# A change to a kernel

A Trainium2 kernel in raw Bass. Each change is traced through the code before it is run; then its result is given, and at the end why.

## The inputs

The reference program's inputs, by name, type and shape:

~~~text
x: float32 [8, 100, 512]
ctx_1024: float32 [8, 722, 512]
mask_BxS2_bk0: bool [8, 722]
g_xattn: float32 [2]
g_ffn: float32 [2]
L0_xattn_ln_x_g: float32 [512]
L0_xattn_ln_x_b: float32 [512]
L0_xattn_ln_l_g: float32 [512]
L0_xattn_ln_l_b: float32 [512]
L0_xattn_Wq: float32 [512, 1024]
L0_xattn_Wkv: float32 [512, 2048]
L0_xattn_Wout: float32 [1024, 512]
L0_xattn_ln_o_g: float32 [512]
L0_xattn_ln_o_b: float32 [512]
L0_ffn_router_w: float32 [512, 4]
L0_ffn_router_b: float32 [4]
L0_ffn_w1: float32 [4, 512, 2048]
L0_ffn_w3: float32 [4, 512, 2048]
L0_ffn_w2: float32 [4, 2048, 512]
L1_xattn_Wq: float32 [512, 512]
L1_xattn_bq: float32 [512]
L1_xattn_Wk: float32 [512, 512]
L1_xattn_bk: float32 [512]
L1_xattn_Wv: float32 [512, 512]
L1_xattn_bv: float32 [512]
L1_xattn_Wo: float32 [512, 512]
L1_xattn_bo: float32 [512]
L1_ffn_Wg: float32 [8, 512]
L1_ffn_W1: float32 [8, 1024, 512]
L1_ffn_W2: float32 [8, 1024, 512]
L1_ffn_W3: float32 [8, 512, 1024]
~~~

## The kernel

This version passes the check below. Parts that the changes do not touch are left out, as marked.

~~~python
import concourse.bass as bass
from concourse import mybir
from contextlib import ExitStack, contextmanager
F32 = mybir.dt.float32
F32R = mybir.dt.float32r
U8 = mybir.dt.uint8
ALU = mybir.AluOpType
ACT = mybir.ActivationFunctionType
AX = mybir.AxisListType
class Chain:
    def __init__(self, eng, sem):
        self.eng, self.sem, self.base, self.n = eng, sem, 1, 0
    def link(self, ins):
        self.n += 1
        ins.then_inc(self.sem, 1)
        self.eng.wait_ge(self.sem, self.base + self.n)
# ... lines 17 to 23 left out
        self.base, self.n = start + per * turns, 0
class RoutingAhead:
    def __init__(self, nc, name, ctx, x_shape, router_t, bias, logits):
        B, M, D = x_shape
        P = 128
        KD, E = D // P, router_t.shape[1]
        self.router_t, self.bias, self.experts = router_t, bias, E
        self.loads = 1 if bias is None else 2
        self.loaded, self.stored = (nc.alloc_semaphore(f"{name}_ahead_{n}") for n in ("loaded", "stored"))
        self.logits = logits[:, 0:B * E].rearrange("p (b e) -> p b e", e=E)
# ... lines 34 to 37 left out
    def load(self, eng):
        E = self.experts
        eng.dma_start(self.r_t[:, :, :], self.router_t.rearrange("(k p) e -> p k e", p=128), allow_slow_non_contiguous=True).then_inc(self.loaded, 16)
        if self.bias is not None:
            eng.dma_start(self.r_bias[:, :], self.bias.rearrange("(a e) -> a e", a=1).to_broadcast([128, E])).then_inc(self.loaded, 16)
def perceiver_attention(nc, ctx_rows, x_in, keep_mask, ln_x_g, ln_x_b, ln_l_g, ln_l_b, wq, wkv, wout,
                        ln_o_g, ln_o_b, gate, x_out, ahead):
    B, M, D = x_in.shape
    N = ctx_rows.shape[1]
    P = 128
# ... lines 48 to 64 left out
    BANK = 512
    PART = [(0, BANK), (BANK, KEYS - BANK)]
    NEED = [sum(1 for t in range(CT) if KCOLS[t] < c + n) for c, n in PART]
    HB = B // 2
# ... lines 69 to 73 left out
    HM = HB * M
    with ExitStack() as ctx:
        def sb(name, shape, dt=F32, where=ctx):
            return where.enter_context(nc.sbuf_tensor("a_" + name, shape, dt))
        def ps(name, shape):
            return ctx.enter_context(nc.psum_tensor("a_" + name, shape, F32))
        def sem(name):
            return nc.alloc_semaphore("a_" + name)
# ... lines 82 to 156 left out
        const_done = sem("const_done")
# ... lines 158 to 201 left out
        routed = sem("routed")
# ... lines 203 to 286 left out
        def _(sp):
# ... lines 288 to 291 left out
            def load_mask(b):
                sp.dma_start(mask_u8[0:M, :], keep_mask[b, :].rearrange("(a n) -> a n", a=1).to_broadcast([M, N])).then_inc(mask_loaded, 16)
            def load_latents(b):
                for dst, src in ((kvin_hi, lt_dram_hi), (kvin_lo, lt_dram_lo)):
                    for first, end, at in ((0, M, N),) if b % 2 == 0 else ((0, HD, KEYS - HD), (HD, M, N)):
                        sp.dma_start(dst[b % 2][:, :, at:at + end - first].bitcast(F32), src[b, :, :, first:end]).then_inc(lt_loaded, 16)
# ... lines 298 to 303 left out
            def store_queries(h):
                for dst, src in ((q_dram_hi, qs_hi), (q_dram_lo, qs_lo)):
                    sp.dma_start(dst[HB * h:HB * h + HB].rearrange("b p h m -> p b h m"), src[:, :, :, :].bitcast(F32)).then_inc(q_stored, 16)
# ... lines 307 to 309 left out
            for h in range(2):
                sp.dma_start(lat[0:M, HB * h:HB * h + HB, :], x_in[HB * h:HB * h + HB].rearrange("b p d -> p b d")).then_inc(l_loaded[h], 16)
# ... lines 312 to 315 left out
            for t, src in ((gain_x, ln_x_g), (bias_x, ln_x_b)):
                sp.dma_start(t[:, :], src.rearrange("(a n) -> a n", a=1).to_broadcast([P, D])).then_inc(x_gain_loaded, 16)
            for n in range(KD):
                load_weights(n)
            for t, src in ((gain_o, ln_o_g), (bias_o, ln_o_b)):
                sp.dma_start(t[:, :], src.rearrange("(a n) -> a n", a=1).to_broadcast([P, D])).then_inc(o_gain_loaded, 16)
            sp.dma_start(tanh_g[:, :], gate.to_broadcast([P, 1])).then_inc(o_gain_loaded, 16)
            ahead.load(sp)
            load_mask(0)
            sp.dma_start(res[0:M, :], x_in[0, :, :]).then_inc(res_loaded, 16)
# ... lines 326 to 348 left out
            for b in range(B):
# ... lines 350 to 361 left out
                if b:
                    sp.wait_ge(x_done, b)
                    sp.dma_start(x_out[b - 1, :, :], tail[0:M, :]).then_inc(x_stored, 16)
                    sp.dma_start(res[0:M, :], x_in[b, :, :]).then_inc(res_loaded, 16)
# ... lines 366 to 373 left out
            sp.dma_start(x_out[B - 1, :, :], tail[0:M, :]).then_inc(x_stored, 16)
# ... lines 375 to 378 left out
        def _(pool):
            pool.sem_inc(pool_chain, 1)
            own = Chain(pool, pool_chain)
            nc.gpsimd.memset(ident[:, :], 0.0).then_inc(const_done, 1)
            nc.gpsimd.memset(mean_var[:, :, :], 1.0).then_inc(const_done, 1)
            nc.gpsimd.memset(eps[:, :], EPS).then_inc(const_done, 1)
            nc.gpsimd.memset(probs[:, :, :], 0.0).then_inc(const_done, 1)
            nc.gpsimd.memset(mask_add[:, :], 0.0).then_inc(const_done, 1)
            pool.wait_ge(const_done, 1)
            nc.gpsimd.affine_select(out=ident[:, :], in_=ident[:, :], compare_op=ALU.not_equal, fill=1.0, base=0,
                                    pattern=[[-1, P]], channel_multiplier=1).then_inc(const_done, 1)
            def scale(p):
                for t in range(CT):
# ... lines 392 to 395 left out
                    nc.gpsimd.tensor_tensor(row, row, bias_x[0:n, :], ALU.add).then_inc(scaled_done, 1)
# ... lines 397 to 402 left out
            def add_bias(b):
                pool.wait_ge(res_loaded, 16 * (b + 1))
                nc.gpsimd.tensor_tensor(res[0:M, :], res[0:M, :], bias_o[0:M, :], ALU.add).then_inc(res_done, 1)
# ... lines 406 to 410 left out
        def _(act):
            act.wait_ge(const_done, 5)
# ... lines 413 to 455 left out
            def move_next(b):
                act.wait_ge(xt_ready, b + 1)
                if b:
                    act.wait_ge(routed, b)
# ... lines 460 to 531 left out
        def _(pe):
# ... lines 533 to 650 left out
            def route_next(b):
# ... lines 652 to 663 left out
                ins.then_inc(routed, 1)
# ... lines 665 to 673 left out
            pe.wait_ge(const_done, 6)
            for u in range(2 * KD):
                h, k = divmod(u, KD)
                pe.wait_ge(l_norm_done, HB * (h + 1))
# ... lines 678 to 743 left out
        def _(dve):
# ... lines 745 to 763 left out
            def normalise(tiles):
                for t in tiles:
                    n = CROWS[t]
                    nc.vector.tensor_scalar(rows[0:n, t, :], rows[0:n, t, :], mean_var[0:n, t, 0:1], rstd[0:n, t:t + 1],
                                            ALU.subtract, ALU.mult).then_inc(norm_done, 1)
# ... lines 769 to 774 left out
            def mask(i):
                dve.wait_ge(mask_loaded, 16 * (i + 1))
                nc.vector.tensor_scalar(mask_add[0:M, 0:N], mask_u8[0:M, :], 1.0, FAR, ALU.subtract, ALU.mult).then_inc(mask_done, 1)
                dve.wait_ge(mask_done, i + 1)
            def queries(u):
# ... lines 780 to 782 left out
                nc.vector.scalar_tensor_tensor(qs_lo[:, :, m, :], src, SCALE, qs_hi[:, :, m, :].bitcast(F32), ALU.mult, ALU.subtract).then_inc(q_lo_done, 1)
# ... lines 784 to 788 left out
            def maximum(n, x):
# ... lines 790 to 792 left out
                nc.vector.tensor_tensor_reduce(out=probs[0:M, x, 0:KEYS], in0=s_ps[0:M, x, 0:KEYS], in1=mask_add[0:M, :], scale=-1.0,
                                               scalar=3.0e38, op0=ALU.add, op1=ALU.min, accum_out=neg_max[0:M, x:x + 1]).then_inc(max_done, 1)
            def divide(n, x):
                dve.wait_ge(exp_done, 2 * n + x + 1)
                own.link(nc.vector.reciprocal(row_inv[0:M, x:x + 1], row_sum[0:M, x:x + 1]))
                nc.vector.tensor_scalar(probs[0:M, x, 0:KEYS], probs[0:M, x, 0:KEYS], row_inv[0:M, x:x + 1], None, ALU.mult).then_inc(p_done, 1)
# ... lines 799 to 823 left out
            def finish(i):
# ... lines 825 to 829 left out
                nc.vector.scalar_tensor_tensor(tail[0:M, :], tail[0:M, :], rstd[0:M, OUT:OUT + 1], res[0:M, :], ALU.mult, ALU.add).then_inc(x_done, 1)
# ... lines 831 to 836 left out
            def normalise_next(b):
                if b < B - 1:
                    dve.wait_ge(x_stored, 16 * b + 16)
                nc.vector.tensor_scalar(normal_of(b), tail[0:M, :], mean_var[0:M, NEXT_IN, 0:1], rstd[0:M, NEXT_IN:NEXT_IN + 1],
                                        ALU.subtract, ALU.mult).then_inc(xn_done, 1)
            def keep_logits(b):
                dve.wait_ge(routed, b + 1)
                if b == 0:
                    dve.wait_ge(ahead.loaded, 16 * ahead.loads)
                nc.vector.tensor_tensor(ahead.logits[0:M, b, :], route_bank(b)[0:M, 0:ahead.experts], ahead.r_bias[0:M, :], ALU.add).then_inc(route_sem(b), 1)
# ... lines 847 to 850 left out
            def low_latents(h):
                for k in range(KD):
                    dve.wait_ge(lt_hi_done, KD * h + k + 1)
                    at = (slice(0, P), k, slice(HM * h, HM * h + HM))
                    nc.vector.tensor_tensor(lt_lo[at], lat_t[at], lt_hi[at].bitcast(F32), ALU.subtract).then_inc(lt_lo_done, 1)
            for b in range(B):
                dve.wait_ge(l_loaded[b // HB], 16)
# ... lines 858 to 865 left out
            nc.vector.tensor_tensor(l_var[0:M, :], l_var[0:M, :], l_rstd[0:M, :], ALU.mult).then_inc(l_var_done, 1)
# ... lines 867 to 869 left out
            for b in range(B):
                nc.vector.tensor_scalar(lat[0:M, b, :], lat[0:M, b, :], l_mean_var[0:M, b, 0:1], l_rstd[0:M, b:b + 1],
                                        ALU.subtract, ALU.mult).then_inc(l_norm_done, 1)
            dve.wait_ge(const_done, 2)
# ... lines 874 to 895 left out
            for t in (gain_o, bias_o):
                nc.vector.tensor_scalar(t[:, :], t[:, :], tanh_g[:, 0:1], None, ALU.mult).then_inc(o_gain_done, 1)
            dve.wait_ge(const_done, 5)
            for i in range(B):
                for hp in range(PAIRS):
# ... lines 901 to 941 left out
                    for kind, *at in extras(i, hp):
                        if kind == "in":
                            prepare(*at)
# ... lines 945 to 963 left out
    nc.tensor.matmul(out, left_hi, right_lo, start=False, stop=False)
    return nc.tensor.matmul(out, left_lo, right_hi, start=False, stop=stop)
TOP = 2
def slots(tokens, experts):
    n = (TOP * tokens - experts) // 128 + experts
    return n + n % 2
# ... lines 970 to 975 stand in the diff
        KD, FG = D // P, HIDDEN // E
        def sb(n, shape, dt=F32, where=ctx):
            return where.enter_context(nc.sbuf_tensor(f"{name}_{n}", shape, dt))
        self.wab_hi = sb("wab_hi", [P, E, KD, 2 * FG], F32R)
        with ExitStack() as early:
            self.wab_raw = sb("wab_raw", [P, E, KD, 2 * FG], where=early)
# ... lines 982 to 984 left out
            self.at_row = sb("at_row", [P, B * TOP, P], F32R, where=front)
            self.in_slot = sb("in_slot", [P, B * TOP, 2, slots(tokens, E)], F32R, where=front)
        self.y_got = self.x_res = None
        if last:
            with ExitStack() as back:
                self.y_got = sb("y_got", [P, B, TOP, D], where=back)
# ... lines 991 to 997 stand in the diff
    PAD = B // 2
    KD = D // P
    E = routing.experts
    FG = HIDDEN // E
    FC = FG // P
    G = pieces.shape[0]
    PIECES = pieces.shape[1]
# ... lines 1005 to 1007 left out
    CORE, TAIL = core, SLOTS - core
    RING = 4
    BANK = 512
    DIRECT = min(core, LAST)
# ... lines 1012 to 1018 left out
    with ExitStack() as ctx:
        def sb(n, shape, dt=F32, where=ctx):
            return where.enter_context(nc.sbuf_tensor(f"{name}_{n}", shape, dt))
        def sem(n):
            return nc.alloc_semaphore(f"{name}_{n}")
        if tensors is None:
            tensors = ExpertTensors(nc, name, ctx, B, T, D, E, core, x_out is not None)
        wab_hi, wab_lo, x_hi, x_lo = tensors.wab_hi, tensors.wab_lo, tensors.x_hi, tensors.x_lo
        at_row, in_slot, y_got, x_res = tensors.at_row, tensors.in_slot, tensors.y_got, tensors.x_res
        logits = routing.logits
        wy_hi = sb("wy_hi", [P, E, FC, D], F32R)
        wy_lo = sb("wy_lo", [P, E, FC, D], F32R)
        y_acc = sb("y_acc", [P, CORE, D])
        raw = sb("raw", [P, RING, D])
        h_sb = sb("h_sb", [P, 2, FG])
        ident = sb("ident", [P, P])
        expert = sb("expert", [1, SLOTS + 1], U32)
# ... lines 1036 to 1042 stand in the diff
        free = [tensors.scratch[:, :]]
        def cut(*dims):
            n = 1
            for d in dims:
                n *= d
            piece, free[0] = free[0][:, 0:n], free[0][:, n:]
            if len(dims) == 2:
# ... lines 1050 to 1054 left out
        sums = [cut(PAD + B, E) for _ in range(4)]
        pos = cut(B, E)
        above, equal = (cut(B, E, E) for _ in range(2))
        before, starts_of = (cut(E, E) for _ in range(2))
        pos_f, offset = (cut(B, TOP) for _ in range(2))
        earlier = cut(P)
# ... lines 1061 to 1072 left out
        banks = ctx.enter_context(nc.psum_tensor(f"{name}_banks", [P, 8, BANK], F32))
# ... lines 1074 to 1079 left out
        y_scattered = sem("y_scattered") if handed is None else handed.scattered
# ... lines 1081 to 1083 left out
        const_done = sem("const_done")
# ... lines 1085 to 1156 left out
        def _(sp):
            for n in range(0, DIRECT, 2):
                sp.dma_start(y_acc[:, n:n + 2, :], pieces[0, n:n + 2, :, :].rearrange("c p d -> p c d")).then_inc(direct_loaded[n // 2], 16)
            def load(q, n):
                g, c = divmod(n, PIECES)
                if in_place(n):
                    if c == NEAR:
                        sp.wait_ge(h_ready[q], SIZE[q] * g)
                    if (c - NEAR) % PAIR == 0:
                        to = tensors.wab_raw[:, :, :, :].rearrange("p e k f -> p (e k f)")[:, BANK * c:BANK * (c + PAIR)].rearrange("p (c d) -> p c d", d=D)
                        sp.dma_start(to, pieces[g, c:c + PAIR, :, :].rearrange("c p d -> p c d")).then_inc(place_loaded[(c - NEAR) // PAIR][q], 16)
# ... lines 1168 to 1174 left out
                sp.dma_start(raw[:, slot % RING, :], pieces[g, c, :, :]).then_inc(raw_loaded[slot % RING][q], 16)
            sp.dma_start(tanh_g[:, :], gate.to_broadcast([P, 1])).then_inc(c_loaded, 16)
            def load_again():
                if x_out is not None:
                    sp.dma_start(x_res[0:M, :, :], x_in.rearrange("b p d -> p b d")).then_inc(x_again, 16)
# ... lines 1180 to 1225 left out
            for b in range(B):
                sp.wait_ge(x_done, b + 1)
                for at, first, end in ((0, 0, M - TURN), (M - TURN, M - TURN, M)) if b % 2 == 0 else ((TURN, 0, M - TURN), (0, M - TURN, M)):
                    sp.dma_start(x_out[b, at:at + end - first, :], x_res[first:end, b, :]).then_inc(x_stored, 16)
# ... lines 1230 to 1232 left out
        def _(pool):
            for q in range(2):
                pool.sem_inc(wlo_pool[q], LOW0)
            nc.gpsimd.memset(before, 1.0).then_inc(const_done, 1)
            nc.gpsimd.memset(earlier, 1.0).then_inc(const_done, 1)
            nc.gpsimd.memset(ones, 1.0).then_inc(const_done, 1)
            pool.wait_ge(const_done, 3)
            nc.gpsimd.affine_select(out=before, in_=before, compare_op=ALU.is_gt, fill=0.0, base=0,
                                    pattern=[[1, E], [-1, E]], channel_multiplier=0).then_inc(const_done, 1)
            nc.gpsimd.affine_select(out=earlier, in_=earlier, compare_op=ALU.is_gt, fill=0.0, base=0,
                                    pattern=[[1, P]], channel_multiplier=-1).then_inc(const_done, 1)
            for n in range(4):
                nc.gpsimd.memset(sums[n][:, 0:PAD, :], 0.0).then_inc(const_done, 1)
            nc.gpsimd.memset(table[:, :], 0.0).then_inc(const_done, 1)
            nc.gpsimd.memset(ident[:, :], 0.0).then_inc(const_done, 1)
            pool.wait_ge(const_done, 11)
            nc.gpsimd.affine_select(out=ident[:, :], in_=ident[:, :], compare_op=ALU.not_equal, fill=1.0, base=0,
                                    pattern=[[-1, P]], channel_multiplier=1).then_inc(const_done, 1)
# ... lines 1251 to 1257 left out
            def gather_rows(q):
                for s in range(SIZE[q]):
# ... lines 1260 to 1262 left out
                    nc.gpsimd.indirect_dma_start(y_acc[:, s, :], None, routing.xn_dram[:, :],
                                                 bass.IndirectOffsetOnAxis(ap=rows_at[:, 0, n:n + 1], axis=0)).then_inc(rows_loaded[n], 16)
# ... lines 1265 to 1284 left out
            if handed is not None:
                pool.sem_inc(handed.tail_done, 1)
        @block.scalar
        def _(act):
# ... lines 1289 to 1303 left out
            def group(q, g, turning):
                for s in range(SIZE[q]):
# ... lines 1306 to 1309 left out
                    nc.scalar.activation(h_sb[:, s % 2, :], banks[:, H + s % 2, 0:FG], ACT.Silu).then_inc(s_done[q], 1)
# ... lines 1311 to 1322 left out
            nc.scalar.activation(p_exp[0:M, :, :], p_exp[0:M, :, :], ACT.Exp).then_inc(exp_done, 1)
            act.wait_ge(c_loaded, 16)
            nc.scalar.activation(tanh_g[:, :], tanh_g[:, :], ACT.Tanh).then_inc(tanh_done, 1)
            act.wait_ge(const_done, 11)
# ... lines 1327 to 1346 left out
        def _(pe):
            pe.wait_ge(const_done, 5)
            nc.tensor.matmul(banks[:, CONST, 0:P], ones, earlier, start=True, stop=True)
            nc.tensor.matmul(banks[:, CONST, P:P + 1], earlier, ones[:, 0:1], start=True, stop=True).then_inc(iota_ready, 1)
            pe.wait_ge(chosen_done, 1)
            flat = "p b e -> p (b e)"
            nc.tensor.matmul(banks[:, POS, B * E:2 * B * E], ones[0:M, :], chosen[0:M, :, :].rearrange(flat), start=True, stop=True).then_inc(count_ready, 1)
            nc.tensor.matmul(banks[0:M, POS, 0:B * E], earlier[0:M, 0:M], chosen[0:M, :, :].rearrange(flat), start=True, stop=True).then_inc(count_ready, 1)
# ... lines 1355 to 1367 left out
            pe.wait_ge(const_done, 12)
# ... lines 1369 to 1394 left out
            def first_group(q, turning, experts):
                size = SIZE[q]
                with pe.Fori(0, 1):
# ... lines 1398 to 1400 left out
                    for s in range(size):
                        if turning:
                            pe.wait_ge(xlo_done[q], s + 1)
                        pe.wait_ge(wlo_dve[q], LOW0 + PER + PER * experts[s])
# ... lines 1405 to 1414 left out
            def other_groups(q, experts):
                size = SIZE[q]
                with pe.Fori(0, G - 2) as i:
                    g = i + 1
                    for s in range(size):
                        pe.wait_ge(wlo_pool[q], LOW0 + POOL_FIRST + PER + PIECES * i + PER * experts[s])
# ... lines 1421 to 1429 left out
                with pe.Fori(G - 2, G - 1) as i:
                    g = i + 1
                    for s in range(size):
                        pe.wait_ge(wlo_pool[q], LOW0 + POOL_FIRST + PER + PIECES * i + PER * experts[s])
                        hidden(q, g, s, experts[s])
# ... lines 1435 to 1439 left out
                        if s >= lead:
                            project(q, g, s - lead, experts[s - lead])
                    turn_hidden(q, g, size - 1)
                    for s in range(size - lead, size):
                        project(q, g, s, experts[s])
# ... lines 1445 to 1457 left out
        def _(dve):
            dve.sem_inc(chain, 1)
            for q in range(2):
                dve.sem_inc(h_done[q], H0)
                dve.sem_inc(lo_done[q], LO0)
                dve.sem_inc(add_done[q], ADD0)
# ... lines 1464 to 1477 stand in the diff
            dve.wait_ge(iota_ready, 1)
            own.link(nc.vector.tensor_copy(iota, banks[:, CONST, 0:P]))
            nc.vector.tensor_scalar(slot_at, iota[:, 0:SLOTS + 1], float(P), None, ALU.mult)
            nc.vector.tensor_scalar(row_at, iota, -float(P), None, ALU.add)
            own.link(nc.vector.tensor_copy(token, banks[:, CONST, P:P + 1]))
            nc.vector.tensor_scalar(unused_at, slot_at[:, 0:SLOTS], token[:, 0:1], float(1 + TOP * T), ALU.add, ALU.add)
            own.link(nc.vector.tensor_scalar(token_of[0:M, :], iota[0:M, 0:B], float(M), token[0:M, 0:1], ALU.mult, ALU.add))
            for k in range(TOP):
                ins = nc.vector.tensor_scalar(pair_of[0:M, :, k], token_of[0:M, :], float(TOP), float(k + 1), ALU.mult, ALU.add)
            own.link(ins)
            dve.wait_ge(const_done, 9)
            dve.wait_ge(count_ready, 2)
            each = slice(PAD, PAD + B)
            own.link(nc.vector.tensor_copy(sums[0][:, each, :], banks[:, POS, B * E:2 * B * E].rearrange("p (b e) -> p b e", e=E)))
            for n, d in enumerate((1, 2, 4)):
                own.link(nc.vector.tensor_tensor(sums[n + 1][:, each, :], sums[n][:, each, :], sums[n][:, PAD - d:PAD - d + B, :], ALU.add))
            total = sums[3][:, PAD + B - 1, :]
            own.link(nc.vector.tensor_tensor(filled, total.unsqueeze(2).to_broadcast([P, E, TILES]),
                                             slot_at[:, 0:TILES].unsqueeze(1).to_broadcast([P, E, TILES]), ALU.is_gt))
            own.link(nc.vector.tensor_reduce(count, filled, axis=AX.X, op=ALU.add))
            own.link(nc.vector.tensor_tensor(starts_of, before, count.unsqueeze(1).to_broadcast([P, E, E]), ALU.mult))
            own.link(nc.vector.tensor_reduce(start, starts_of, axis=AX.X, op=ALU.add))
            own.link(nc.vector.tensor_tensor(end, start, count, ALU.add))
            own.link(nc.vector.tensor_tensor(passed, iota[:, 0:SLOTS].unsqueeze(2).to_broadcast([P, SLOTS, E]), end.unsqueeze(1).to_broadcast([P, SLOTS, E]), ALU.is_ge))
            own.link(nc.vector.tensor_reduce(expert_f, passed, axis=AX.X, op=ALU.add))
            nc.vector.tensor_scalar(expert[:, 0:SLOTS], expert_f[0:1, :], float(E - 1), None, ALU.min).then_inc(expert_done, 1)
            own.link(nc.vector.tensor_tensor(pos[0:M, :, :], banks[0:M, POS, 0:B * E].rearrange("p (b e) -> p b e", e=E),
                                             sums[3][0:M, PAD - 1:PAD - 1 + B, :], ALU.add))
            own.link(nc.vector.scalar_tensor_tensor(pos[0:M, :, :], start[0:M, :].unsqueeze(1).to_broadcast([M, B, E]), float(P),
                                                    pos[0:M, :, :], ALU.mult, ALU.add))
            for k in range(TOP):
                own.link(nc.vector.scalar_tensor_tensor(work[0:M, :, :], rank[0:M, :, :], float(k), pos[0:M, :, :], ALU.is_equal, ALU.mult))
                own.link(nc.vector.tensor_reduce(pos_f[0:M, :, k], work[0:M, :, :], axis=AX.X, op=ALU.add))
# ... lines 1511 to 1523 left out
            for n in range(TOP):
                i = slice(B * n, B * n + B)
                nc.vector.tensor_tensor(at_row[0:M, i, :], row_at[0:M, :].unsqueeze(1).to_broadcast(ROWS),
                                        passing[:, i].unsqueeze(2).to_broadcast(ROWS), ALU.is_equal).then_inc(at_row_done, 1)
# ... lines 1528 to 1535 left out
            nc.vector.tensor_copy(rows_at[:, 0, :], banks[:, CONST, 0:SLOTS]).then_inc(rows_done, 1)
# ... lines 1537 to 1548 left out
            def add(q, g, s):
                n = SIZE[q] * g + s
                dve.wait_ge(y_ready[q], n + 1)
                if g == 0:
                    nc.vector.tensor_copy(y_acc[:, s, :], banks[:, Y + s % 4, :]).then_inc(add_done[q], 1)
                else:
                    dve.wait_ge(add_done[q], ADD0 + n - SIZE[q] + 1)
                    nc.vector.tensor_tensor(y_acc[:, s, :], y_acc[:, s, :], banks[:, Y + s % 4, :], ALU.add).then_inc(add_done[q], 1)
            def group(q, g, turning):
                size = SIZE[q]
                for s in range(size):
                    n = size * g + s
                    dve.wait_ge(s_done[q], n + 1)
                    nc.vector.tensor_tensor(h_sb[:, s % 2, :], h_sb[:, s % 2, :], banks[:, H + s % 2, FG:2 * FG], ALU.mult).then_inc(h_done[q], 1)
# ... lines 1563 to 1614 left out
class ContextAhead:
    def __init__(self, nc, ctx, over, tokens, ctx_pieces, wk_t, wv_t):
        self.ctx_pieces, self.wk_t, self.wv_t = ctx_pieces, wk_t, wv_t
        KD, P, self.width = ctx_pieces.shape[1:]
        W = wk_t.shape[2]
        PIECE = KD * self.width
        def sb(n, shape, dt=F32, where=ctx):
            return where.enter_context(nc.sbuf_tensor("ahead_" + n, shape, dt))
# ... lines 1623 to 1656 left out
    def load_part(self, eng, c, part):
        KD = self.ctx_pieces.shape[1]
# ... lines 1659 to 1665 left out
class SumsAhead:
    RING = 4
    def __init__(self, nc, ctx, x_in, y_pairs, core):
        B, M, D = x_in.shape
        P = 128
        self.core, self.x_in, self.y_pairs, self.M = core, x_in, y_pairs, M
        self.y_got = ctx.enter_context(nc.sbuf_tensor("sums_y_got", [P, self.RING, TOP, D], F32))
        self.x_mid = ctx.enter_context(nc.sbuf_tensor("sums_x_mid", [P, B, D], F32))
        self.y_more = ctx.enter_context(nc.sbuf_tensor("sums_y_more", [P, B - self.RING, TOP, D], F32))
# ... lines 1675 to 1679 left out
    def load_stream(self, eng):
        R = self.RING
        for h in range(2):
            for p in PARTS:
                eng.dma_start(self.x_mid[p, R * h:R * h + R, :], self.x_in[R * h:R * h + R, p, :].rearrange("b p d -> p b d")).then_inc(self.x_loaded[h], 16)
    def load_half(self, eng, h):
        M = self.M
        for b in range(self.RING * h, self.RING * h + self.RING):
# ... lines 1688 to 1694 stand in the diff
    HD = D // H
    KD = D // P
    QH = P // HD
    HH = H // 2
    T = B * M
    HT = T // 2
    HB = B // 2
    BJ = ahead.width // QH
    J = BJ // B
    BANK = 512
    RING = sums.RING
    EPS = 1e-5
    SCALE = HD ** -0.5
    with ExitStack() as ctx:
        def sb(n, shape, dt=F32, where=ctx):
            return where.enter_context(nc.sbuf_tensor("g_" + n, shape, dt))
        def sem(n):
            return nc.alloc_semaphore("g_" + n)
        with ExitStack() as early:
            first_lo = sb("first_lo", [P, RING, TOP, D], F32R, where=early)
        sb("sums", [P, (RING * TOP + B) * D])
        y_got, x_mid, sums_of, x_loaded, y_loaded = sums.y_got, sums.x_mid, sums.of, sums.x_loaded, sums.y_loaded
# ... lines 1717 to 1725 left out
        s_max = sb("s_max", [P, 2, 2, HH])
        s_sum = sb("s_sum", [P, 2, 2, HH])
        tanh_g = sb("tanh_g", [P, 1])
        eps = sb("eps", [P, 1])
        ident = sb("ident", [P, P])
        stats = sb("stats", [P, B, 6])
# ... lines 1732 to 1737 stand in the diff
        q_late = ahead.flat[2][:, 0:KD * HT].rearrange("p (k t) -> p k t", t=HT)
        q_t = [[*(ahead.rest_x[:, HT * k:HT * k + HT] for k in range(KD - 1)), ahead.rest_w[:, 0:HT]], [q_late[:, k, :] for k in range(KD)]]
        probs = ahead.flat[2][:, KD * T:KD * T + 2 * H * J].rearrange("p (u n) -> p u n", u=2)
        probs_t = [t[:, 0:H * M] for t in ahead.last]
        x_next = [t[:, KD * T:KD * T + HB * D].rearrange("p (b d) -> p b d", d=D) for t in ahead.flat[0:2]]
        room = [t[:, :, :].rearrange("p k n -> p (k n)") for t in (ahead.wk, ahead.wv)]
        fits = room[0].shape[1] // (KD * M)
        next_t = [room[b // fits][:, KD * M * (b % fits):KD * M * (b % fits + 1)].rearrange("p (k q) -> p k q", q=M) for b in range(B)]
        v_nat = y_got[:, :, :, :].rearrange("p u k d -> p (u k) d")
        banks = ctx.enter_context(nc.psum_tensor("g_banks", [P, 8, BANK], F32))
        S, VN, TP, O, Y = 0, 4, 4, 6, 7
# ... lines 1749 to 1752 left out
        const_done = sem("const_done")
# ... lines 1754 to 1784 left out
        out_ready = sem("out_ready")
        x_done = sem("x_done")
        x_stored = sem("x_stored")
        next_var = sem("next_var")
        next_std = sem("next_std")
        next_norm = sem("next_norm")
        next_turned = sem("next_turned")
        next_moved = sem("next_moved")
        routed = sem("routed")
        chain = sem("chain")
        ROUTED = 3
        GROUPS = ((0, 1, 2, 3), (4, 5), (6, 7))
        bank_use = {}
        for kind, n in (("k", 0), ("v", 0), *(("x", b) for b in range(HB)), ("k", 1), ("v", 1), *(("q", m) for m in range(KD)),
                        ("k", 2), ("v", 2), *(("x", b) for b in range(HB, B)), *(("q", m) for m in range(KD, 2 * KD)),
                        ("k", 3), ("v", 3)):
            bank_use[kind, n] = len(bank_use)
        BANK_USES = len(bank_use) // 4
        assert len(bank_use) % 4 == 0
        def fill_bank(*key):
            return banks[:, bank_use[key] % 4, :]
        def fill_free(*key):
            return bank_free[bank_use[key] % 4]
        def s_banks(n):
            return banks[0:M, S + 2 * (n % 2):S + 2 * (n % 2) + 2, :]
        block = ctx.enter_context(nc.Block())
        @block.sync
        def _(sp):
            sp.dma_start(bias[:, :, :], bias_qkv).then_inc(bias_loaded, 16)
            sp.wait_ge(sums.tail_done, 1)
            sp.wait_ge(sums.scattered, 16 * sums.core)
            sums.load_half(sp, 0)
            sp.dma_start(wq_raw[:, :, :], wq_t).then_inc(wq_loaded, 16)
            ahead.load_piece(sp, 1)
            sums.load_half(sp, 1)
# ... lines 1820 to 1822 left out
            sp.dma_start(wo_raw[:, :, :], wo_t).then_inc(wo_loaded, 16)
            sp.dma_start(tanh_g[:, :], gate.to_broadcast([P, 1])).then_inc(c_loaded, 16)
            sp.dma_start(bo_b[0:M, :], bo.rearrange("(a n) -> a n", a=1).to_broadcast([M, D])).then_inc(c_loaded, 16)
            routing.load(sp)
            def store_normal(group):
                for b in group:
                    sp.wait_ge(next_norm, b + 1)
                    sp.dma_start(routing.xn_dram[M * b:M * b + M, :], x_next[b // HB][0:M, b % HB, :]).then_inc(routing.stored, 16)
            for b in range(B):
                sp.wait_ge(x_done, b + 1)
                sp.dma_start(x_out[b, :, :], x_mid[0:M, b, :]).then_inc(x_stored, 16)
                if b == 5:
                    store_normal(GROUPS[0])
                if b == 6:
                    store_normal(GROUPS[1])
            store_normal(GROUPS[2])
            sp.wait_ge(x_stored, 16 * B)
            sp.wait_ge(routing.stored, 16 * B)
        @block.gpsimd
        def _(pool):
            nc.gpsimd.memset(ident[:, :], 0.0).then_inc(const_done, 1)
            nc.gpsimd.memset(eps[:, :], EPS).then_inc(const_done, 1)
            pool.wait_ge(const_done, 2)
# ... lines 1846 to 1851 stand in the diff
                nc.gpsimd.tensor_tensor(x_mid[0:M, b, :], x_mid[0:M, b, :], bo_b[0:M, :], ALU.add).then_inc(base_done, 1)
        @block.scalar
        def _(act):
            act.wait_ge(bias_loaded, 16)
            nc.scalar.activation(q_bias[:, :], bias[:, 0, :], ACT.Copy, scale=SCALE).then_inc(q_bias_done, 1)
            def move_keys(c):
                act.wait_ge(kv_ready, 2 * c + 1)
                for r in range(QH):
                    p = slice(HD * r, HD * r + HD)
# ... lines 1861 to 1866 left out
            def deviations(h):
                act.wait_ge(var_done, h + 1)
                b = slice(HB * h, HB * h + HB)
# ... lines 1870 to 1885 left out
            act.wait_ge(const_done, 2)
# ... lines 1887 to 1903 left out
            def element(b):
# ... lines 1905 to 1907 left out
                nc.scalar.activation(v_nat[0:J, b, :], banks[0:J, VN + b % 4, :], ACT.Copy).then_inc(vn_done, 1)
# ... lines 1909 to 1911 left out
            def move_t(n, r):
# ... lines 1913 to 1915 left out
                nc.scalar.activation(probs_t[n % 2][0:J, 4 * M * r:4 * M * r + 4 * M], banks[0:J, TP + r % 2, 0:4 * M], ACT.Copy).then_inc(t_done, 1)
# ... lines 1917 to 1920 left out
            def move_next(b):
                act.wait_ge(next_turned, b + 1)
                nc.scalar.activation(next_t[b], banks[:, b % 3, :].rearrange("p (k q) -> p k q", q=P)[:, :, 0:M], ACT.Copy).then_inc(next_moved, 1)
# ... lines 1924 to 1952 left out
        def _(pe):
# ... lines 1954 to 1988 left out
            pe.wait_ge(const_done, 3)
# ... lines 1990 to 2005 left out
            def scores(n):
                if n >= 2:
                    pe.wait_ge(sub_done, n - 1)
                for c in range(KD):
                    at = QH * J * (c % 2)
# ... lines 2011 to 2019 left out
            def attend(n):
# ... lines 2021 to 2023 left out
                for h in range(H):
                    p, c = HD * (h % QH), M * (h // QH)
                    ins = nc.tensor.matmul(banks[p:p + HD, O, c:c + M], v_nat[0:J, n, HD * h:HD * h + HD], probs_t[n % 2][0:J, M * h:M * h + M],
                                           start=True, stop=True)
                ins.then_inc(o_ready, 1)
            def project(n):
# ... lines 2030 to 2034 left out
                t = slice(M * n, M * n + M)
                for k in range(KD):
                    ins = three(nc, banks[0:M, Y, :], xn_hi[:, k, t], xn_lo[:, k, t], wo_hi[:, k, :], wo_lo[:, k, :], k == 0, k == KD - 1)
                ins.then_inc(out_ready, 1)
            def turn_next(b):
# ... lines 2040 to 2043 left out
                for k in range(KD):
                    ins = nc.tensor.transpose(banks[:, b % 3, P * k:P * k + M], x_next[b // HB][0:M, b % HB, P * k:P * k + P], ident[0:M, 0:M])
                ins.then_inc(next_turned, 1)
            def route_next(b):
                if b == 0:
                    pe.wait_ge(routing.loaded, 16 * routing.loads)
                pe.wait_ge(next_moved, b + 1)
                E = routing.experts
                for k in range(KD):
                    ins = nc.tensor.matmul(banks[0:M, ROUTED, E * b:E * b + E], next_t[b][:, k, :], routing.r_t[:, k, :], start=(k == 0), stop=(k == KD - 1))
                ins.then_inc(routed, 1)
            def route_group(g):
                for n, b in enumerate(GROUPS[g]):
                    turn_next(b)
                    if n:
                        route_next(b - 1)
                route_next(GROUPS[g][-1])
            for n in range(4):
                pe.wait_ge(bank_free[n], BANK_USES)
            for b in range(4):
                element(b)
            scores(0)
            for b in range(4, B):
                element(b)
# ... lines 2068 to 2086 left out
        def _(dve):
            dve.sem_inc(chain, 1)
            own = Chain(dve, chain)
            def combine(b):
# ... lines 2091 to 2093 left out
                for k in range(TOP):
                    own.link(nc.vector.scalar_tensor_tensor(x_mid[0:M, b, :], sums_of(b)[:, k, :], gates[0:M, b, k:k + 1], x_mid[0:M, b, :],
# ... lines 2096 to 2102 left out
            def normalise(h):
# ... lines 2104 to 2106 left out
                for b in range(b0, b0 + HB):
                    nc.vector.tensor_scalar(x_norm[h][0:M, b - b0, :], x_mid[0:M, b, :], mean_var[0:M, b, 0:1], rstd[0:M, b:b + 1],
                                            ALU.subtract, ALU.mult).then_inc(norm_done, 1)
# ... lines 2110 to 2122 left out
            for b in range(HB):
                low_query_weights(b)
                low_tokens(b)
            for b in range(HB, B):
# ... lines 2127 to 2131 left out
            for b in range(HB, B):
                low_tokens(b)
            def rows(t, n):
                return t[0:M, n % 2, :, :].unsqueeze(3).to_broadcast([M, 2, HH, J])
            def lower(n):
                s = s_banks(n)[:, :, 0:HH * J].rearrange("p r (h j) -> p r h j", j=J)
                dve.wait_ge(s_ready, n + 1)
                own.link(nc.vector.tensor_reduce(s_max[0:M, n % 2, :, :], s, axis=AX.X, op=ALU.max))
# ... lines 2140 to 2142 left out
            def divide(n):
# ... lines 2144 to 2146 left out
                own.link(nc.vector.tensor_reduce(total, p, axis=AX.X, op=ALU.add))
                own.link(nc.vector.reciprocal(total, total))
                nc.vector.tensor_tensor(p, p, rows(s_sum, n), ALU.mult).then_inc(p_done, 1)
            def finish(n):
                dve.wait_ge(out_ready, n + 1)
                dve.wait_ge(base_done, n + 1)
                nc.vector.scalar_tensor_tensor(x_mid[0:M, n, :], banks[0:M, Y, :], tanh_g[0:M, 0:1], x_mid[0:M, n, :],
                                               ALU.mult, ALU.add).then_inc(x_done, 1)
            def low_output(n):
                dve.wait_ge(ohi_done, n + 1)
# ... lines 2157 to 2162 stand in the diff
                ins = nc.vector.bn_aggr(mean_var[0:M, b, :], stats[0:M, b, :])
                if any(b == group[-1] for group in GROUPS):
                    ins.then_inc(next_var, 1)
            def next_normal(g):
                group = GROUPS[g]
                at = slice(group[0], group[-1] + 1)
                dve.wait_ge(next_std, g + 1)
                own.link(nc.vector.reciprocal(rstd[0:M, at], std[0:M, at]))
                for b in group:
                    nc.vector.tensor_scalar(x_next[b // HB][0:M, b % HB, :], x_mid[0:M, b, :], mean_var[0:M, b, 0:1], rstd[0:M, b:b + 1],
                                            ALU.subtract, ALU.mult).then_inc(next_norm, 1)
# ... lines 2174 to 2179 left out
                nc.vector.tensor_tensor(wo_lo[:, k, :], wo_raw[:, k, :], wo_hi[:, k, :].bitcast(F32), ALU.subtract).then_inc(wo_lo_done, 1)
            dve.wait_ge(tanh_done, 1)
            nc.vector.tensor_scalar(bo_b[0:M, :], bo_b[0:M, :], tanh_g[0:M, 0:1], None, ALU.mult).then_inc(bo_done, 1)
            for n in range(B):
                if n + 2 < B:
                    lower(n + 2)
                    divide(n + 2)
                if n == 6:
                    next_normal(0)
                if n:
                    finish(n - 1)
                low_output(n)
                if n:
# ... lines 2193 to 2203 stand in the diff
                    g_wq_t, g_wk_t, g_wv_t, g_wo_t, g_bias, g_bo, g_ctx,
                    m_wg_t, f_pieces, m_pieces, out):
    B, M, D = x.shape
    P = 128
    x1, x3 = (nc.dram_tensor(f"x_after_{n}", x.shape, F32, kind="Internal").ap() for n in (1, 3))
    y1, y2 = (nc.dram_tensor(f"y_{n}", [1 + TOP * B * M + P * slots(B * M, w.shape[1]), D], F32, kind="Internal").ap()
              for n, w in enumerate((f_router_w, m_wg_t)))
    with ExitStack() as ctx:
        logits = ctx.enter_context(nc.sbuf_tensor("logits", [P, B * m_wg_t.shape[1]], F32))
# ... lines 2213 to 2218 stand in the diff
        least = -(-B * M * TOP // P)
        even = m_wg_t.shape[1] * -(-B * M * TOP // m_wg_t.shape[1] // P)
        with nc.cleanup_on_exit(), ExitStack() as held:
            with ExitStack() as early:
                tensors = ExpertTensors(nc, "f", early, B, B * M, D, f_router_b.shape[0], least + least % 2, False)
            ahead = ContextAhead(nc, held, (tensors.wab_hi, tensors.wab_lo, tensors.x_hi, tensors.x_lo), B * M, g_ctx, g_wk_t, g_wv_t)
# ... lines 2225 to 2234 stand in the diff
        "L0_ffn_router_w", "L0_ffn_router_b",
        "g_wq_t", "g_wk_t", "g_wv_t", "g_wo_t", "g_bias_qkv", "L1_xattn_bo", "g_ctx",
        "m_wg_t", "f_pieces", "m_pieces"]
def weight_pieces(np, w_a, w_b, w_y):
    E, D, F = w_a.shape
    P = 128
    KD, FG = D // P, HIDDEN // E
    G, FC = F // FG, FG // P
    ab = np.stack([np.asarray(w).reshape(E, KD, P, G, FG) for w in (w_a, w_b)], axis=4)
    ab = ab.transpose(3, 2, 0, 1, 4, 5).reshape(G, P, -1, D).transpose(0, 2, 1, 3)
    y = np.asarray(w_y).reshape(E, G, FC, P, D).transpose(1, 0, 2, 3, 4).reshape(G, E * FC, P, D)
    return np.ascontiguousarray(np.concatenate([ab, y], axis=1))
def context_pieces(np, rows, heads, together):
    B, N, D = rows.shape
    P = 128
    J, C = N // heads, heads // together
    a = rows[:, 0:J * heads, :].reshape(B, J, C, together, D // P, P)
    return np.ascontiguousarray(a.transpose(2, 4, 5, 3, 0, 1).reshape(C, D // P, P, together * B * J))
def kernel(**inputs):
# ... lines 2254 to 2259 left out
    inputs["f_pieces"] = weight_pieces(_np, inputs["L0_ffn_w1"], inputs["L0_ffn_w3"], inputs["L0_ffn_w2"])
    inputs["m_pieces"] = weight_pieces(_np, *(_np.swapaxes(_np.asarray(inputs["L1_ffn_" + w]), 1, 2) for w in ("W1", "W2", "W3")))
    for n in "qkvo":
        inputs[f"g_w{n}_t"] = _np.asarray(inputs["L1_xattn_W" + n]).T.reshape(4, 128, 512).transpose(1, 0, 2)
    inputs["g_bias_qkv"] = _np.stack([_np.asarray(inputs["L1_xattn_b" + n]).reshape(-1, 128).T for n in "qkv"], axis=1)
    inputs["m_wg_t"] = _np.asarray(inputs["L1_ffn_Wg"]).T
    inputs["g_ctx"] = context_pieces(_np, _np.asarray(inputs["ctx_1024"]), 16, 4)
    rolled = _np.array(inputs["x"])
    rolled[1::2] = _np.roll(rolled[1::2], -TURN, axis=1)
# ... lines 2269 to 2272 left out
        args.append(nc.dram_tensor(name, a.shape, _mybir.dt.from_np(a.dtype), kind="ExternalInput").ap())
# ... lines 2274 to 2277 left out
~~~

## The check

Each version is built for the chip and then run in the instruction-level simulator with its race detector on. The run must end, and the outputs must be finite and agree with the reference within bounds. A version can fail by a data race, a semaphore race, a deadlock, NaN or inf, wrong values, a read of memory that it has not written, or a refusal by the build. The simulator fills memory that was never written with NaN and refuses most reads of bytes that still belong to an earlier tile.

## Change 1, to the kernel above

~~~diff
--- before.py
+++ after.py
@@ -970,6 +970,15 @@
 HIDDEN = 1024
 TURN = 36
 PARTS = (slice(0, 96), slice(96, 100))
+def order_experts(nc, own, logits, above, equal, before, rank):
+    M, B, E = logits.shape
+    other = logits.unsqueeze(2).to_broadcast([M, B, E, E])
+    this = logits.unsqueeze(3).to_broadcast([M, B, E, E])
+    nc.vector.tensor_tensor(above, other, this, ALU.is_gt)
+    own.link(nc.vector.tensor_tensor(equal, other, this, ALU.is_equal))
+    own.link(nc.vector.tensor_tensor(equal, equal, before.unsqueeze(1).to_broadcast([M, B, E, E]), ALU.mult))
+    own.link(nc.vector.tensor_tensor(above, above, equal, ALU.add))
+    return nc.vector.tensor_reduce(rank, above, axis=AX.X, op=ALU.add)
 class ExpertTensors:
     def __init__(self, nc, name, ctx, B, tokens, D, E, core, last):
         P = 128
@@ -991,7 +1000,7 @@
                 self.x_res = sb("x_res", [P, B, D], where=back)
         self.x_hi = sb("x_hi", [P, core, KD, P], F32R)
         self.x_lo = sb("x_lo", [P, core, KD, P], F32R)
-def gated_experts(nc, name, x_in, routing, pieces, gate, gates, y_pairs, x_out, core, tensors=None, ahead=None, handed=None):
+def gated_experts(nc, name, x_in, routing, pieces, gate, gates, ranks, y_pairs, x_out, core, tensors=None, ahead=None, handed=None):
     B, M, D = x_in.shape
     P = 128
     T = B * M
@@ -1036,7 +1045,9 @@
         rows_at = sb("rows_at", [P, 2, SLOTS], U32)
         tanh_g = sb("tanh_g", [P, 1])
         table = sb("table", [1, 2])
-        p_exp, rank, work = (sb(n, [P, B, E]) for n in ("p_exp", "rank", "work"))
+        both_ranks = [ranks[:, B * E * n:B * E * n + B * E].rearrange("p (b e) -> p b e", e=E) for n in range(2 if x_out is None else 1)]
+        rank, p_exp = both_ranks if x_out is None else (both_ranks[0], sb("p_exp", [P, B, E]))
+        work = sb("work", [P, B, E])
         l_max, p_sum = (sb(n, [P, B]) for n in ("l_max", "p_sum"))
         ht_hi = sb("ht_hi", [P, CORE, FC, P], F32R)
         ht_lo = sb("ht_lo", [P, CORE, FC, P], F32R)
@@ -1464,14 +1475,9 @@
                 dve.sem_inc(wlo_dve[q], LOW0)
             own = Chain(dve, chain)
             dve.wait_ge(const_done, 4)
-            other = logits[0:M, :, :].unsqueeze(2).to_broadcast([M, B, E, E])
-            this = logits[0:M, :, :].unsqueeze(3).to_broadcast([M, B, E, E])
             picked = chosen[0:M, :, :]
-            nc.vector.tensor_tensor(above[0:M, :, :, :], other, this, ALU.is_gt)
-            own.link(nc.vector.tensor_tensor(equal[0:M, :, :, :], other, this, ALU.is_equal))
-            own.link(nc.vector.tensor_tensor(equal[0:M, :, :, :], equal[0:M, :, :, :], before[0:M, :, :].unsqueeze(1).to_broadcast([M, B, E, E]), ALU.mult))
-            own.link(nc.vector.tensor_tensor(above[0:M, :, :, :], above[0:M, :, :, :], equal[0:M, :, :, :], ALU.add))
-            own.link(nc.vector.tensor_reduce(rank[0:M, :, :], above[0:M, :, :, :], axis=AX.X, op=ALU.add))
+            if x_out is None:
+                own.link(order_experts(nc, own, logits[0:M, :, :], above[0:M, :, :, :], equal[0:M, :, :, :], before[0:M, :, :], rank[0:M, :, :]))
             nc.vector.tensor_scalar(picked, rank[0:M, :, :], TOP - 0.5, None, ALU.is_lt).then_inc(chosen_done, 1)
             own.link(nc.vector.tensor_reduce(l_max[0:M, :], logits[0:M, :, :], axis=AX.X, op=ALU.max))
             nc.vector.tensor_tensor(p_exp[0:M, :, :], logits[0:M, :, :], l_max[0:M, :].unsqueeze(2).to_broadcast([M, B, E]), ALU.subtract).then_inc(shift_done, 1)
@@ -1688,7 +1694,7 @@
             rows = self.y_pairs[1 + TOP * M * b:1 + TOP * M * (b + 1), :].rearrange("(m k) d -> m (k d)", k=TOP)
             for p in PARTS:
                 eng.dma_start(self.of(b).rearrange("p k d -> p (k d)")[p, :], rows[p, :]).then_inc(self.y_loaded[b], 16)
-def strided_attention(nc, x_in, y_pairs, gates, ahead, sums, wq_t, bias_qkv, wo_t, bo, gate, x_out, routing):
+def strided_attention(nc, x_in, y_pairs, gates, ranks, ahead, sums, wq_t, bias_qkv, wo_t, bo, gate, x_out, routing):
     B, M, D = x_in.shape
     P = 128
     H = 16
@@ -1732,6 +1738,10 @@
         mean_var = sb("mean_var", [P, B, 2])
         std = sb("std", [P, B])
         rstd = sb("rstd", [P, B])
+        E = routing.experts
+        before = sb("before", [P, E, E])
+        above, equal = (sb(n, [P, HB, E, E]) for n in ("above", "equal"))
+        rank = ranks[:, 0:B * E].rearrange("p (b e) -> p b e", e=E)
         xn_hi, xn_lo = ahead.xn_hi, ahead.xn_lo
         x_norm = [y_got[:, :, 0, :], ahead.flat[0][:, KD * T:KD * T + HB * D].rearrange("p (b d) -> p b d", d=D)]
         first_lo = first_lo[:, :, 1, 0:HT]
@@ -1846,6 +1856,10 @@
             nc.gpsimd.affine_select(out=ident[:, :], in_=ident[:, :], compare_op=ALU.not_equal, fill=1.0, base=0,
                                     pattern=[[-1, P]], channel_multiplier=1).then_inc(const_done, 1)
             nc.gpsimd.memset(k_bd[:, :, :, :], 0.0).then_inc(zero_k, 1)
+            nc.gpsimd.memset(before[:, :, :], 1.0).then_inc(const_done, 1)
+            pool.wait_ge(const_done, 4)
+            nc.gpsimd.affine_select(out=before[:, :, :], in_=before[:, :, :], compare_op=ALU.is_gt, fill=0.0, base=0,
+                                    pattern=[[1, E], [-1, E]], channel_multiplier=0).then_inc(const_done, 1)
             pool.wait_ge(bo_done, 1)
             for b in range(B):
                 pool.wait_ge(norm_done, b + 1)
@@ -2157,6 +2171,13 @@
                 t = slice(M * n, M * n + M)
                 nc.vector.tensor_tensor(xn_lo[:, :, t], banks[:, O, 0:KD * M].rearrange("p (k q) -> p k q", q=M), xn_hi[:, :, t].bitcast(F32),
                                         ALU.subtract).then_inc(olo_done, 1)
+            def order(g):
+                group = GROUPS[g]
+                at = slice(group[0], group[-1] + 1)
+                dve.wait_ge(routed, group[-1] + 1)
+                dve.wait_ge(const_done, 5)
+                own.link(nc.vector.tensor_copy(routing.logits[0:M, at, :], banks[0:M, ROUTED, E * group[0]:E * (group[-1] + 1)].rearrange("p (b e) -> p b e", e=E)))
+                own.link(order_experts(nc, own, routing.logits[0:M, at, :], above[0:M, 0:len(group), :, :], equal[0:M, 0:len(group), :, :], before[0:M, :, :], rank[0:M, at, :]))
             def next_moments(b):
                 dve.wait_ge(x_done, b + 1)
                 own.link(nc.vector.bn_stats(stats[0:M, b, :], x_mid[0:M, b, :]))
@@ -2193,11 +2214,12 @@
                     next_moments(n - 1)
                 if n == 7:
                     next_normal(1)
+                    order(0)
             finish(B - 1)
             next_moments(B - 1)
             next_normal(2)
-            dve.wait_ge(routed, B)
-            nc.vector.tensor_copy(routing.logits[0:M, :, :], banks[0:M, ROUTED, 0:B * routing.experts].rearrange("p (b e) -> p b e", e=routing.experts))
+            order(1)
+            order(2)
 def flamingo_layers(nc, x, ctx_1024, mask_BxS2_bk0, g_xattn, g_ffn,
                     a_ln_x_g, a_ln_x_b, a_ln_l_g, a_ln_l_b, a_wq, a_wkv, a_wout, a_ln_o_g, a_ln_o_b,
                     f_router_w, f_router_b,
@@ -2213,6 +2235,7 @@
         route1 = RoutingAhead(nc, "f", ctx, x.shape, f_router_w, f_router_b, logits)
         route2 = RoutingAhead(nc, "m", ctx, x.shape, m_wg_t, None, logits)
         gates = ctx.enter_context(nc.sbuf_tensor("gates", [P, B, TOP], F32))
+        ranks = ctx.enter_context(nc.sbuf_tensor("ranks", [P, B * m_wg_t.shape[1]], F32))
         with nc.cleanup_on_exit():
             perceiver_attention(nc, ctx_1024, x, mask_BxS2_bk0, a_ln_x_g, a_ln_x_b, a_ln_l_g, a_ln_l_b, a_wq, a_wkv, a_wout,
                                 a_ln_o_g, a_ln_o_b, g_xattn[0:1], x1, route1)
@@ -2225,10 +2248,10 @@
             with ExitStack() as early:
                 sums = SumsAhead(nc, early, x1, y1, least + least % 2)
             with nc.cleanup_on_exit():
-                gated_experts(nc, "f", x1, route1, f_pieces, g_ffn[0:1], gates, y1, None, least + least % 2, tensors, ahead, sums)
-            strided_attention(nc, x1, y1, gates, ahead, sums, g_wq_t, g_bias, g_wo_t, g_bo, g_xattn[1:2], x3, route2)
+                gated_experts(nc, "f", x1, route1, f_pieces, g_ffn[0:1], gates, ranks, y1, None, least + least % 2, tensors, ahead, sums)
+            strided_attention(nc, x1, y1, gates, ranks, ahead, sums, g_wq_t, g_bias, g_wo_t, g_bo, g_xattn[1:2], x3, route2)
         with nc.cleanup_on_exit():
-            gated_experts(nc, "m", x3, route2, m_pieces, g_ffn[1:2], gates, y2, out, even)
+            gated_experts(nc, "m", x3, route2, m_pieces, g_ffn[1:2], gates, ranks, y2, out, even)
 _INS = ["x_rolled", "ctx_1024", "mask_BxS2_bk0", "g_xattn", "g_ffn",
         "L0_xattn_ln_x_g", "L0_xattn_ln_x_b", "L0_xattn_ln_l_g", "L0_xattn_ln_l_b", "L0_xattn_Wq", "L0_xattn_Wkv",
         "L0_xattn_Wout", "L0_xattn_ln_o_g", "L0_xattn_ln_o_b",
~~~

### Trace

1. Hunks in order.
 - `order_experts` is new: two compares, a multiply, an add and a reduce on VectorE over `above`, `equal`, `before` and `rank`.
 - `gated_experts` takes `ranks`. `rank` becomes a view of it. `p_exp` is the second view in the first expert block and its own tensor in the second. `work` stays separate.
 - The inline ordering in `gated_experts` moves under `if x_out is None`.
 - `strided_attention` takes `ranks` and gains `E`, `before` [128,E,E], `above` and `equal` [128,HB,E,E], and a `rank` view.
 - GpSimd there gains a memset and an affine_select of `before`; `const_done` rises from 3 to 5.
 - VectorE gains `order(g)`, which reads PSUM bank `ROUTED` = 3. It is called once after `next_normal(1)` and twice at the end, replacing one copy behind `dve.wait_ge(routed, B)`.
 - `flamingo_layers` allocates `ranks` [128, B*E_m] and passes it on.

2. Who writes `rank` before the second expert block reads it? `GROUPS = ((0, 1, 2, 3), (4, 5), (6, 7))`, so B = 8. `order(0)` writes b 0..3, `order(1)` 4..5 and `order(2)` 6..7: all eight, rows 0:M. The second block reads `rank[0:M, :, :]` at `picked`. The name and columns agree, since both use `B*E` columns from 0 with the E of `m_wg_t`. The attention's block ends before `gated_experts(nc, "m", ...)` starts its own, so the bytes are present.

3. Does the first expert block fit its two views? It needs 2*B*E_f columns out of B*E_m. E_f and E_m are input shapes. The split works if E_m is at least 2*E_f; `logits[:, 0:B * E]` already allows the first router to be narrower. Nothing printed shows a misfit. `p_exp` is last used inside that block, and `order` overwrites those bytes only in the next one.

4. Are the VectorE steps inside `order_experts` ordered? `above` is written without a link, then `equal` is written with `own.link`, which waits on the chain. The multiply and the add are each linked, and the add that reads `above` comes two waits after its write. VectorE is strict FIFO by the Trainium skill's PSUM page. The final reduce is linked by both callers. Between groups, `above` is rewritten only after the earlier reduce's link. That set of accesses closes.

5. Is `before` ready? GpSimd does the memset (the 4th increment), then `pool.wait_ge(const_done, 4)`, then the affine_select (the 5th), and `order` has `dve.wait_ge(const_done, 5)`. Existing waits are `act.wait_ge(const_done, 2)` and `pe.wait_ge(const_done, 3)`. All increments come from GpSimd instructions: two memsets, a wait for 2, the ident select as 3, then `k_bd`, then the new ones. Could the new memset's increment stand in for the ident select's at the wait for 3? Per the GPSIMD page, an instruction completes only when all eight cores are done, and each core handles its queue in order. The select therefore reaches completion first.

6. What happens in bank 3 when the copy is split into groups? The writer is `route_next(b)`:
 `nc.tensor.matmul(banks[0:M, ROUTED, E * b:E * b + E], ... start=(k == 0) ...)`, followed by `ins.then_inc(routed, 1)`. All eight batches go to the same bank and the same quadrants. Before the change, the only reader waited for `routed` = 8, so TensorE had finished with the bank. Now `order(0)` waits for `routed` = 4, and TensorE still has b = 4, 5, 6, 7 to write there.

7. Is the group 1 write held until `order(0)`'s copy is done? VectorE at n = 7 runs `lower` and `divide` not at all (n+2 = 9), then `finish(6)`, `low_output(7)`, `next_moments(6)`, `next_normal(1)` and `order(0)`. `next_normal(1)` raises `next_norm` to 6, and it comes before the copy. What TensorE needs for b = 4 is then `x_next` for 4 (next_norm 5), its transpose into bank 4 % 3 = 1, ScalarE's `move_next(4)` (next_moved 5), and then `route_next(4)` into bank 3. The printed `route_next` waits only for `routing.loaded` (b = 0) and `next_moved`. None of these depends on the copy. The copy itself increments only `chain`, which VectorE alone waits on in the printed code.

8. Could a left-out wait order them? Lines 2040 to 2043 in `turn_next` and 2068 to 2086 in the TensorE loop are not printed. The change does not touch them, so they cannot name an event made for `order`. Only a VectorE event after `order(0)`, such as `x_done` 8 from `finish(7)`, could order them by accident. The printed lines show none needed for group 1.

9. The same test for `order(1)`: it waits for `routed` = 6. Just before it, `next_normal(2)` has raised `next_norm` to 8. After route 5, TensorE can therefore transpose 6 and 7, and ScalarE moves them. `route_next(6)` then writes bank 3 at columns 6E..7E while the VectorE copy reads columns 4E..6E of the same bank. The only VectorE work after `order(1)` is `order(2)`, which waits for TensorE. Nothing after `order(1)` increments a semaphore that TensorE is shown to wait on, so no accidental ordering is available. `order(2)` waits for 8 and is clean.

10. Do disjoint columns excuse it? The PSUM page of the Trainium skill says that a TensorE write and a VectorE read of one bank and quadrant at the same time raise `PSUM_COLLISION`, disjoint columns included, and that the guard must be by bank and quadrant. Both use partitions 0:M of bank 3, so the quadrants coincide.

11. Do the `start=True` flags damage finished logits? The first matmul of b = 4 clears written-bits over the bank, not data. Columns 0..4E keep their values and receive no further accumulation. Values are intact apart from the collision.

12. Can `order(0)` deadlock? It needs `routed` = 4, which needs `next_norm` 4 (from n = 6) and ScalarE's moves 0..3. VectorE now blocks before `finish(7)` and `next_normal(2)`. If ScalarE placed move 3 behind the third deviation there would be a cycle. That order is left out, and nothing printed points to it.

13. Operands and space: `order`'s copy takes one PSUM input, and the compares use the same four-dimensional broadcast shapes as before. New space is small, about 2*4*E*E*4 bytes plus E*E*4 per partition; the total cannot be formed.

14. Weighing: the handoff of `rank`, the chain links and the `before` table hold up. The likely first failure is the unordered pair in bank 3: `order(0)`'s copy against `route_next(4)`, and, with still less chance of accidental ordering, `order(1)`'s copy against `route_next(6)`. The expected result is a report of a data race by PSUM bank. A pass would need the unseen TensorE lines to hold groups back or the detector to ignore disjoint columns. A deadlock through the unseen ScalarE order is a smaller possibility.

Verdict before the run: it fails with a data race (chance of passing: 20 in 100).

### Result

The version failed with a data race.

~~~text
PsumBankConflict: PSUM bank conflict (core 0): PE WRITE(g_banks) and the earlier DVE READ(g_banks) both use PSUM bank 3, partitions 0-31, and nothing orders them: the earlier instruction is DVE instruction #1746 and engine PE is only synchronized with DVE instructions through #1745.
Prior Instruction I-21244 : DVE TensorCopy wait:S[g_const_done]>=5 out=[dt.float32@logits_set:[[64, 100], [1, 32]]] in=[dt.float32@g_banks_set+1536:[[4096, 100], [1, 32]]]  update:S[g_chain]++1
Current Instruction I-20926 :  PE Matmult wait:S[g_next_moved]>=5 out=[dt.float32@g_banks_set+1568:[[4096, 100], [1, 8]]] in=[dt.float32@m_ahead_r_t_set:[[32, 128], [1, 8]], dt.float32@ahead_wk_set+1600:[[2048, 128], [1, 100]]] start_tensor_calc=True stop_tensor_calc=False tile_size=(128, 128) tile_position=(0, 0) 
~~~

## Trying a fix

Step 7 found this: DVE instruction #1746 is `order(0)`'s copy from bank 3, and the PE Matmult with `g_next_moved>=5` is `route_next(4)`. TensorE must wait for each copy; step 9's pair needs it too. A wait in `route_next` leaves `turn_next` free.

~~~diff
--- before.py
+++ after.py
@@ -1801,4 +1801,5 @@
         next_turned = sem("next_turned")
         next_moved = sem("next_moved")
+        logits_kept = sem("logits_kept")
         routed = sem("routed")
         chain = sem("chain")
@@ -2062,4 +2063,7 @@
                 if b == 0:
                     pe.wait_ge(routing.loaded, 16 * routing.loads)
+                for g in range(1, len(GROUPS)):
+                    if b == GROUPS[g][0]:
+                        pe.wait_ge(logits_kept, g)
                 pe.wait_ge(next_moved, b + 1)
                 E = routing.experts
@@ -2177,5 +2181,6 @@
                 dve.wait_ge(routed, group[-1] + 1)
                 dve.wait_ge(const_done, 5)
-                own.link(nc.vector.tensor_copy(routing.logits[0:M, at, :], banks[0:M, ROUTED, E * group[0]:E * (group[-1] + 1)].rearrange("p (b e) -> p b e", e=E)))
+                nc.vector.tensor_copy(routing.logits[0:M, at, :], banks[0:M, ROUTED, E * group[0]:E * (group[-1] + 1)].rearrange("p (b e) -> p b e", e=E)).then_inc(logits_kept, 1)
+                dve.wait_ge(logits_kept, g + 1)
                 own.link(order_experts(nc, own, routing.logits[0:M, at, :], above[0:M, 0:len(group), :, :], equal[0:M, 0:len(group), :, :], before[0:M, :, :], rank[0:M, at, :]))
             def next_moments(b):
~~~

The first matmuls of b = 4 and b = 6 now follow the copies of the groups before them. Each copy needs only `routed` of its own group, so no cycle appears if TensorE routes the groups in order, as is likely. VectorE still waits for its copy before the compares. One more semaphore must fit, and `order(1)`, `order(2)` and the handoff of `rank` may not yet have been exercised. Chance of passing: 88 in 100.

The patched version passed the check.

The pass shows that with both new waits the run ends without a race report or a deadlock; the patched version was not run on a chip. It cures the fault and gives up only the overlap of `route_next(4)` and `route_next(6)`, and of what TensorE issues after each, with the copies they wait for.

"TensorE must wait for each copy" is too wide: nothing follows `order(2)`'s. "Each copy needs only `routed`" omits `dve.wait_ge(const_done, 5)`. The forecast guessed TensorE's group order from left-out lines.

## Why change 1 failed

The deciding rule is the message's and the Trainium skill's PSUM page: a TensorE write and a VectorE read of one bank and quadrant must be ordered even at disjoint columns. Before the change, `dve.wait_ge(routed, B)` put the single copy behind all the matmuls into the bank. By that page a chip would be harmed if the two overlap in time, with `PSUM_COLLISION` and mostly wrong data for the reader.

The trace in hindsight. Steps 6 and 7 decided it. Step 10's bank-and-quadrant rule and step 11's kept data hold.

Step 13 is false in "the same four-dimensional broadcast shapes as before": in the attention the batch extent is now 4 or 2, against 8; the fault does not depend on it. Its sum of new space also leaves out `ranks`, which is B*E_m*4 bytes per partition.

Step 8 rested on left-out TensorE lines; the message settles that they hold no ordering for the reported pair. Step 9's pair was not tested without a wait, since the first pair stopped the check; the patched version closes it with `logits_kept` at 2. Step 12's deadlock did not appear in the patched version, which keeps VectorE's order, moves its wait for the copy from `chain` to `logits_kept` and adds the waits on TensorE. Step 3's E_m is 8 by the message; E_f is 4 by the list of inputs.

To carry over. When one read of a PSUM bank after all its matmuls is split into reads per group, check for each group that the matmuls of the next group into the same quadrants of that bank are ordered after the previous read, even where the columns are disjoint.
